# A change to a kernel

A Trainium2 kernel in raw Bass. Each change is traced through the code before it is run; then its result is given, and at the end why.

## The inputs

From the reference program:

~~~python
kernel_name = 'mk_adj_preln_d2_adj_64_a04720'
_drawn_inputs = setup_inputs
def setup_inputs(seed: int = 0):
    np.random.seed(seed)
    _w = jnp.asarray
    def _rec_inputs():
        import jax
        import jax.numpy as jnp
        _gk = jax.random.key(seed)
        x = -0.000929 + 1 * jax.random.normal(jax.random.fold_in(_gk, 1), (8192, 64), jnp.float32)
        _a = jax.random.bernoulli(jax.random.fold_in(_gk, 2), 0.00195312, (8192, 8192))
        _a = jnp.logical_or(_a, jnp.eye(8192, dtype=bool))
        _af = _a.astype(jnp.float32)
        _af = _af * jax.random.uniform(jax.random.fold_in(_gk, 3), (8192, 8192), jnp.float32, 0.05, 1)
        adj = _af
        return x, adj
    x, adj = _rec_inputs()
    def _L0_gnn_setup():
        import jax, jax.numpy as jnp
        import numpy as np
        N = 16384
        F = 64
        O = 64
        key = jax.random.key(seed)
        k1, k2, k3 = jax.random.split(key, 3)
        features = jax.random.normal(k1, (N, F), dtype=jnp.float32)
        adj = jax.random.uniform(k2, (N, N), dtype=jnp.float32)
        W = jax.random.normal(k3, (O, 2 * F), dtype=jnp.float32)
        return {'features': features, 'adj': adj, 'W': W}
    _L0_gnn_all = _L0_gnn_setup()
    _L0_gnn_in = {k: v for k, v in _L0_gnn_all.items() if k in ('W', )}
    del _L0_gnn_all
    def _L1_gnn_setup():
        import jax, jax.numpy as jnp
        import numpy as np
        N, D_IN, D_OUT = (8192, 64, 64)
        MAX_NEIGH = 100
        DECAY = 0.5
        key = jax.random.key(seed)
        k1, k2, k3, k4 = jax.random.split(key, 4)
        stdv = 1.0 / np.sqrt(D_OUT)
        inputs = {'input': jax.random.normal(k1, (N, D_IN), dtype=jnp.float32), 'adj': jax.random.randint(k2, (N, N), 0, 2).astype(jnp.float32), 'weight': jax.random.uniform(k3, (D_IN, D_OUT), minval=-stdv, maxval=stdv, dtype=jnp.float32), 'bias': jax.random.uniform(k4, (D_OUT,), minval=-stdv, maxval=stdv, dtype=jnp.float32)}
        return inputs
    _L1_gnn_all = _L1_gnn_setup()
    _L1_gnn_in = {k: v for k, v in _L1_gnn_all.items() if k in ('weight', 'bias', )}
    del _L1_gnn_all
    return {
        "x": x,
        "adj": adj,
        "L0_gnn_W": _L0_gnn_in["W"],
        "L1_gnn_weight": _L1_gnn_in["weight"],
        "L1_gnn_bias": _L1_gnn_in["bias"],
    }
def setup_inputs(seed=0):
    import zlib
    import numpy as np
    out = dict(_drawn_inputs(seed))
    spreads = {}
    factors = {'L1_gnn_bias': 4.366}
    for name, (base, spread) in spreads.items():
        noise = np.random.default_rng([zlib.crc32(name.encode()), seed]).standard_normal(out[name].shape)
        drawn = base * np.exp(spread * noise) if base else spread * noise
        out[name] = jnp.asarray(drawn.astype(out[name].dtype))
    for name, factor in factors.items():
        out[name] = (out[name] * factor).astype(out[name].dtype)
    return out
~~~

## The kernel

This version passes the check below.

~~~python
from contextlib import ExitStack
import concourse.bass as bass
from concourse import mybir
ALU = mybir.AluOpType
ACT = mybir.ActivationFunctionType
AX_X = mybir.AxisListType.X
RMAX = bass.bass_isa.ReduceOp.max
F32 = mybir.dt.float32
BF16 = mybir.dt.bfloat16
F16 = mybir.dt.float16
U8 = mybir.dt.uint8
I16 = mybir.dt.int16
P = 128
F = 64
CHUNK = 512
STRIP = 2 * CHUNK
TILES = STRIP // P
GROUP = 4
SLOTS = 4
SUMS_AT = 2
MERGE_AT = 3
MAX_NEIGH = 100
EPS = 1e-5
SUPPORT_SCALE = 512.0
LO_SCALE = 2048.0
CODE_UNIT = 128.0
UNSCALE = 2.0 ** (127 - MAX_NEIGH) / SUPPORT_SCALE
PE_SUMS = 2
SQUARES_FROM = 2
DVE_SHARE = 2560
def build_program(nc, x_t, adj_t, w_t, weight, bias, out_t):
    strips, groups = adj_t.shape[0], adj_t.shape[1]
    tiles = groups * GROUP
    blocks = groups // SLOTS
    assert groups % SLOTS == 0 and blocks >= 2 and strips >= 2 and tiles == strips * TILES
    ends = [tiles * e // 64 for e in (64, 56, 48, 32, 16, 0)]
    pieces = [(ends[q + 1], ends[q]) for q in range(5)]
    def direct_blocks(s):
        return min(blocks - 1, s * TILES // (GROUP * SLOTS))
    runs = []
    for s in range(strips):
        if s > 1 and direct_blocks(s) == runs[-1][2]:
            runs[-1][1] = s + 1
        else:
            runs.append([s, s + 1, direct_blocks(s), sum(blocks - direct_blocks(q) for q in range(s)),
                         sum(direct_blocks(q) for q in range(s))])
    stored_in = [blocks - direct_blocks(s) for s in range(strips)]
    stored_before = [sum(stored_in[:s]) for s in range(strips)]
    stored_total = sum(blocks - direct_blocks(s) for s in range(strips))
    direct_total = sum(direct_blocks(s) for s in range(strips))
    BLOCK_TILES = GROUP * SLOTS
    def loop(engine, first, end, body):
        if end - first == 1:
            body(first)
        elif end > first:
            with engine.Fori(first, end) as i:
                body(i)
    codes = nc.dram_tensor("codes", (strips * groups, P, GROUP * STRIP), U8, kind="Internal").ap()
    adj_groups = adj_t.rearrange("s g p c -> (s g) p c")
    with ExitStack() as ctx:
        def sb(name, shape, dt):
            return ctx.enter_context(nc.sbuf_tensor(name, shape, dt))
        def psum(name):
            return ctx.enter_context(nc.psum_tensor(name, [P, CHUNK], F32))
        def sem(name):
            return ctx.enter_context(nc.semaphore(name))
        adj = sb("adj", [P, SLOTS, GROUP * STRIP], F32)
        mask = sb("mask", [P, 2, GROUP, STRIP], BF16)
        code = sb("code", [P, SLOTS, GROUP, STRIP], U8)
        deg_acc = sb("deg_acc", [P, GROUP * STRIP], F32)
        deg_part = sb("deg_part", [P, STRIP], F32)
        x_all = sb("x_all", [P, tiles, F], F32)
        h_wrap = sb("h_wrap", [P, GROUP + tiles, F], F32)
        h_all = h_wrap[:, GROUP:, :]
        h_slot = sb("h_slot", [P, SLOTS, GROUP, F], F32)
        h_strip = sb("h_strip", [P, TILES, F], F32)
        support = sb("support", [P, tiles, 2 * F], F16)
        neigh_t = sb("neigh_t", [P, CHUNK], F32)
        feat_t = sb("feat_t", [P, CHUNK], F32)
        w_direct = sb("w_direct", [P, 2, STRIP], BF16)
        partial_t = sb("partial_t", [P, STRIP], F32)
        t_a = sb("t_a", [P, TILES, F], F32)
        t_b = sb("t_b", [P, TILES, F], F32)
        t_c = sb("t_c", [P, TILES, F], F32)
        st = sb("st", [P, 11, 16], F32)
        ident = sb("ident", [P, P], F32)
        ones = sb("ones", [P, F], F32)
        half_ones = sb("half_ones", [P, 2], F32)
        here = sb("here", [P, P], BF16)
        carry = sb("carry", [P, P], BF16)
        zeros = sb("zeros", [P, CHUNK], BF16)
        w1 = sb("w1", [P, 2, F], F32)
        w2 = sb("w2", [P, 2, F], F32)
        wn = sb("wn", [P, 2, F], F32)
        merge = sb("merge", [P, F], F32)
        bias_bc = sb("bias_bc", [P, F], F32)
        wm = sb("wm", [P, 8], F32)
        pe_sums = w_direct[:].rearrange("p a c -> p (a c)").bitcast(F32)[:, 0:CHUNK]
        rank_ps = [psum("rank_a"), psum("rank_b")]
        l0_ps = psum("l0")
        tr_ps = psum("tr")
        agg_ps = psum("agg")
        sup_ps = psum("sup")
        part_ps = ctx.enter_context(nc.psum_tensor("part", [P, STRIP], F32))
        lin_ps = tr_ps[:]
        deg_ps = sup_ps[:, 0:TILES]
        x_in = [sem(f"x_in{q}") for q in range(len(pieces))]
        par_in = sem("par_in")
        adj_in = [sem(f"adj_in{g}") for g in range(SLOTS)]
        hs_in = sem("hs_in")
        code_out = [sem(f"code_out{g}") for g in range(SLOTS)]
        code_in = [sem(f"code_in{g}") for g in range(SLOTS)]
        out_done = [sem(f"out_done{half}") for half in range(2)]
        last_done = sem("last_done")
        sp_waits = sem("sp_waits")
        pool_chain = sem("pool_chain")
        consts = sem("consts")
        wmax_part = sem("wmax_part")
        wmax_all = sem("wmax_all")
        h_ready = sem("h_ready")
        squares_ready = sem("squares_ready")
        pe_sums_done = sem("pe_sums_done")
        pe_sums_ready = sem("pe_sums_ready")
        mask_ready = sem("mask_ready")
        deg_added = sem("deg_added")
        h_moved = sem("h_moved")
        rank_done = sem("rank_done")
        part_used = sem("part_used")
        relu_done = sem("relu_done")
        l0_done = sem("l0_done")
        neigh_ready = sem("neigh_ready")
        deg_ready = sem("deg_ready")
        ht_ps = sem("ht_ps")
        agg_done = sem("agg_done")
        ht_ready = sem("ht_ready")
        lin_done = sem("lin_done")
        h1_ready = sem("h1_ready")
        h1t_ps = sem("h1t_ps")
        h1t_ready = sem("h1t_ready")
        sup_done = sem("sup_done")
        hi_done = sem("hi_done")
        res_ready = sem("res_ready")
        lo_done = sem("lo_done")
        part_ready = sem("part_ready")
        part_done = sem("part_done")
        x1b_ready = sem("x1b_ready")
        var_ready = sem("var_ready")
        std_ready = sem("std_ready")
        own_done = sem("own_done")
        dve_step = sem("dve_step")
        dec_dve = sem("dec_dve")
        dec_act = sem("dec_act")
        l1_done = sem("l1_done")
        o_act = sem("o_act")
        o_dve = sem("o_dve")
        fin_ps = sem("fin_ps")
        y_ready = sem("y_ready")
        feat_o = [neigh_t, deg_part[:, 0:CHUNK]]
        def mask_at(g, k):
            return mask[:, g % 2, k, :]
        LN_STEPS = 9
        def temporaries(count):
            room = support[:].rearrange("p t f -> p (t f)").bitcast(F32)
            return [room[:, q * count * F:(q + 1) * count * F].rearrange("p (t f) -> p t f", f=F) for q in range(2)]
        block = ctx.enter_context(nc.Block())
        @block.sync
        def _(sp):
            def wait(semaphore, count):
                sp.wait_ge(semaphore, count)
                sp.sem_inc(sp_waits, 1)
            for q, (t0, t1) in enumerate(pieces):
                sp.dma_start(x_all[:, t0:t1, :], x_t[:, t0:t1, :]).then_inc(x_in[q], 16)
                if 1 <= q <= SLOTS:
                    sp.dma_start(adj[:, q - 1, :], adj_groups[q - 1]).then_inc(adj_in[q - 1], 16)
            sp.wait_ge(consts, 1)
            for half in range(2):
                rows = slice(half * F, half * F + F)
                sp.dma_start(w1[rows, half, :], w_t[0:F, :]).then_inc(par_in, 16)
                sp.dma_start(w2[rows, half, :], w_t[F:2 * F, :]).then_inc(par_in, 16)
                sp.dma_start(wn[rows, half, :], weight).then_inc(par_in, 16)
            sp.dma_start(bias_bc[:], bias.partition_broadcast(P)).then_inc(par_in, 16)
            def load_block(s, b):
                for g in range(SLOTS):
                    n = s * groups + b * SLOTS + g
                    wait(mask_ready, n - SLOTS + 1)
                    if not isinstance(n, int) or n >= SLOTS + PE_SUMS:
                        wait(deg_added, n - SLOTS + 1 - PE_SUMS)
                    wait(l0_done, n - SLOTS + 1)
                    sp.dma_start(adj[:, g, :], adj_groups[n]).then_inc(adj_in[g], 16)
            load_block(0, 1)
            sp.wait_ge(h_ready, len(pieces))
            sp.dma_start(h_strip[:], h_all[:, 0:TILES, :]).then_inc(hs_in, 16)
            loop(sp, 2, blocks, lambda b: load_block(0, b))
            with sp.Fori(1, strips) as s:
                load_block(s, 0)
                wait(ht_ps, s)
                sp.dma_start(h_strip[:], h_all[:, bass.ds(s * TILES, TILES), :]).then_inc(hs_in, 16)
                loop(sp, 1, blocks, lambda b: load_block(s, b))
            total = strips * groups
            def load_codes(s, b, stored, before, prefetch):
                for g in range(SLOTS):
                    m = (before + b) * SLOTS + g
                    if prefetch:
                        last = total - SLOTS + g + 1
                        sp.wait_ge(mask_ready, last)
                        sp.wait_ge(deg_added, last - PE_SUMS)
                        sp.wait_ge(l0_done, last)
                    else:
                        wait(dec_dve, m - SLOTS + 1)
                        if not isinstance(m, int) or m >= 2 * SLOTS:
                            wait(dec_act, m + 1 - 2 * SLOTS)
                    sp.dma_start(adj[:, g, 0:STRIP].bitcast(U8), codes[s * groups + (stored * SLOTS - 1 - g) - b * SLOTS]
                                 ).then_inc(code_in[g], 16)
            for q in range(SLOTS):
                sp.wait_ge(code_out[q], 16 * blocks)
            load_codes(0, 0, blocks, 0, True)
            load_codes(0, 1, blocks, 0, False)
            loop(sp, 2, blocks, lambda b: load_codes(0, b, blocks, 0, False))
            for q in range(SLOTS):
                sp.wait_ge(code_out[q], 16 * stored_total)
            for s0, s1, direct, stored0, _ in runs[1:]:
                stored = blocks - direct
                def codes_of(s):
                    before = (s - s0) * stored + stored0
                    load_codes(s, 0, stored, before, False)
                    loop(sp, 1, stored, lambda b: load_codes(s, b, stored, before, False))
                loop(sp, s0, s1, codes_of)
            last = strips - 1
            sp.wait_ge(y_ready, strips)
            sp.dma_start(out_t[:, last * TILES:, :], t_a[:] if last % 2 == 0 else t_c[:]).then_inc(last_done, 16)
            sp.wait_ge(last_done, 16)
        @block.gpsimd
        def _(pool):
            steps = [0]
            def link(ins):
                steps[0] += 1
                ins.then_inc(pool_chain, 1)
                pool.wait_ge(pool_chain, steps[0])
            def diagonal(t, value, base):
                link(nc.gpsimd.affine_select(out=t, in_=t, compare_op=ALU.not_equal, fill=value, base=base,
                                             pattern=[[-1, t.shape[1]]], channel_multiplier=1))
            link(nc.gpsimd.memset(here[:], -1.0))
            link(nc.gpsimd.affine_select(out=here[:], in_=here[:], compare_op=ALU.is_gt, fill=0.0, base=0,
                                         pattern=[[-1, P]], channel_multiplier=1))
            diagonal(here[:], float(MAX_NEIGH), 0)
            link(nc.gpsimd.memset(carry[:], -1.0))
            link(nc.gpsimd.affine_select(out=carry[:], in_=carry[:], compare_op=ALU.is_gt, fill=0.0, base=0,
                                         pattern=[[1, P]], channel_multiplier=-1))
            diagonal(carry[:], -1.0 - MAX_NEIGH, 0)
            for matrix in (zeros, w1, w2, wn, ident, half_ones):
                link(nc.gpsimd.memset(matrix[:], 0.0))
            diagonal(ident[:], 1.0, 0)
            link(nc.gpsimd.memset(ones[:], 1.0))
            for half in range(2):
                link(nc.gpsimd.memset(half_ones[half * F:half * F + F, half:half + 1], 1.0))
            link(nc.gpsimd.memset(merge[:], 0.0))
            diagonal(merge[:], UNSCALE, 0)
            diagonal(merge[:], UNSCALE / LO_SCALE, -F)
            nc.gpsimd.nop().then_inc(consts, 1)
            pool.wait_ge(wmax_part, 1)
            nc.gpsimd.partition_all_reduce(wm[:, 3:4], wm[:, 2:3], P, RMAX).then_inc(wmax_all, 1)
            for s in range(strips - 1):
                pool.wait_ge(y_ready, s + 1)
                pool.dma_start(out_t[:, s * TILES:(s + 1) * TILES, :], t_a[:] if s % 2 == 0 else t_c[:]
                               ).then_inc(out_done[s % 2], 16)
            for half in range(2):
                pool.wait_ge(out_done[half], 16 * ((strips - half) // 2))
        @block.tensor
        def _(pe):
            def rank(s, b, g, k, first, start):
                n = s * groups + b * SLOTS + g
                step = 2 * (GROUP * n + k)
                if k == 0:
                    pe.wait_ge(mask_ready, n + 1)
                for c in range(2):
                    cols = slice(c * CHUNK, (c + 1) * CHUNK)
                    if not (first and start):
                        pe.wait_ge(relu_done, step + c - 1)
                    if not start:
                        prev = mask_at(g, k - 1) if k else mask_at(g + 1, GROUP - 1)
                        nc.tensor.matmul(rank_ps[c][:], carry[:], prev[:, cols], start=False, stop=True,
                                         skip_group_check=True)
                    nc.tensor.matmul(rank_ps[c][:], here[:], mask_at(g, k)[:, cols], start=start, stop=True,
                                     skip_group_check=True).then_inc(rank_done, 1)
            def l0(s, b, g, k, first, start, opening_sums):
                n = s * groups + b * SLOTS + g
                if k == 0:
                    pe.wait_ge(adj_in[g], 16 * (s * blocks + b + 1))
                    pe.wait_ge(h_moved, n + 1)
                if start and not first:
                    pe.wait_ge(neigh_ready, s)
                for c in range(2):
                    cols = slice(k * STRIP + c * CHUNK, k * STRIP + (c + 1) * CHUNK)
                    if opening_sums and g < PE_SUMS:
                        ins = nc.tensor.matmul(agg_ps[F * c:F * c + F, :], ones[:], adj[:, g, cols],
                                               start=g == 0 and k == 0, stop=True, skip_group_check=True)
                        if g == PE_SUMS - 1 and k == GROUP - 1 and c == 1:
                            ins.then_inc(pe_sums_done, 1)
                    ins = nc.tensor.matmul(l0_ps[F * c:F * c + F, :], h_slot[:, g, GROUP - 1 - k, :],
                                           adj[:, g, cols], start=start, stop=True, skip_group_check=True)
                if k == GROUP - 1:
                    ins.then_inc(l0_done, 1)
            def in_half(t):
                return slice((t % 4) * P, (t % 4 + 1) * P)
            def in_pair(t):
                return slice((t // 2) * P, (t // 2 + 1) * P)
            def transposes(nodes):
                for t in range(0, TILES, 2):
                    ins = nc.tensor.matmul(tr_ps[:, in_pair(t)], nodes[:, t:t + 2, :].rearrange("p t f -> p (t f)"), ident[:],
                                           start=True, stop=True)
                return ins
            def pair_products(out, matrix):
                for t in range(0, TILES, 2):
                    ins = nc.tensor.matmul(out[:, t * F:(t + 2) * F], feat_t[:, in_pair(t)],
                                           matrix[:].rearrange("p a f -> p (a f)"), start=True, stop=True)
                return ins
            def end_products(s):
                pe.wait_ge(hs_in, 16 * s)
                ins = transposes(h_strip)
                ins.then_inc(ht_ps, 1)
                pe.wait_ge(neigh_ready, s)
                for t in range(TILES // 2):
                    both = agg_ps[:].rearrange("p (half t f) -> p half t f", half=2, f=F)[:, :, t, :]
                    ins = nc.tensor.matmul(both, neigh_t[:, in_half(t)], w2[:], start=True, stop=True)
                ins.then_inc(agg_done, 1)
            def end_linear(s):
                pe.wait_ge(deg_ready, s)
                if not isinstance(s, int) or s > 1:
                    pe.wait_ge(res_ready, s - 1)
                if isinstance(s, int) and s == 1:
                    pe.wait_ge(pe_sums_ready, 1)
                for t in range(TILES):
                    nc.tensor.matmul(deg_ps[:, t:t + 1], deg_part[:, t * P:(t + 1) * P], ones[:, 0:1],
                                     start=True, stop=True, skip_group_check=True)
                    if isinstance(s, int) and s == 1:
                        nc.tensor.matmul(deg_ps[:, t:t + 1], pe_sums[:, in_half(t)], half_ones[:, t // 4:t // 4 + 1],
                                         start=False, stop=True, skip_group_check=True)
                pe.wait_ge(ht_ready, s)
                ins = pair_products(lin_ps, w1)
                ins.then_inc(lin_done, 1)
            def end_h1t(s):
                pe.wait_ge(h1_ready, s)
                ins = transposes(t_c)
                ins.then_inc(h1t_ps, 1)
            def end_support(s):
                pe.wait_ge(h1t_ready, s)
                ins = pair_products(sup_ps, wn)
                ins.then_inc(sup_done, 1)
            def end_partial(s):
                pe.wait_ge(part_ready, s)
                for c in range(2):
                    nc.tensor.matmul(tr_ps[F * c:F * c + F, :], merge[:], partial_t[:, c * CHUNK:(c + 1) * CHUNK],
                                     start=True, stop=True, skip_group_check=True)
                pe.wait_ge(x1b_ready, s)
                for t in range(TILES // 2):
                    both = t_b[:, 2 * t:2 * t + 2, :].rearrange("p t f -> p (t f)")
                    ins = nc.tensor.matmul(tr_ps[:, in_half(t)], both, ident[:], start=False, stop=True, skip_group_check=True)
                ins.then_inc(part_done, 1)
            end_at = {(0, 0): [end_products], (0, 2): [end_linear], (2, 1): [end_h1t], (2, 3): [end_support, end_partial]}
            def clear_direct():
                for c in range(2):
                    nc.tensor.matmul(part_ps[:, c * CHUNK:(c + 1) * CHUNK], zeros[:, 0:P], zeros[:],
                                     start=True, stop=True, skip_group_check=True).then_inc(part_used, 1)
            def l1_direct(s, b, g, k, opening):
                step = 2 * (GROUP * (s * groups + b * SLOTS + g) + k)
                parts = support_of(b * -BLOCK_TILES + (tiles - 1 - g * GROUP - k))
                for c in range(2):
                    cols = slice(c * CHUNK, (c + 1) * CHUNK)
                    if opening and c == 0:
                        pe.wait_ge(part_ready, s)
                    pe.wait_ge(relu_done, step + c + 1)
                    ins = nc.tensor.matmul(part_ps[:, cols], parts, w_direct[:, k % 2, cols],
                                           start=opening, stop=True, skip_group_check=True)
                ins.then_inc(part_used, 1)
            def support_of(tile):
                return support[:, bass.ds(tile, 1), :].rearrange("p a f -> p (a f)")
            def sweep_block(s, b, first, start, direct=False, open_direct=False):
                for g in range(SLOTS):
                    for k in range(GROUP):
                        opening = start and g == 0 and k == 0
                        rank(s, b, g, k, first, opening)
                        l0(s, b, g, k, first, opening, first and start)
                        if direct:
                            l1_direct(s, b, g, k, open_direct and g == 0 and k == 0)
                        if start and not first:
                            for part in end_at.get((g, k), []):
                                part(s)
            pe.wait_ge(consts, 1)
            for s0, s1, direct, _, _ in runs:
                def strip(s):
                    first = s0 == 0
                    sweep_block(s, 0, first, True)
                    loop(pe, 1, blocks - direct, lambda b: sweep_block(s, b, first, False))
                    if direct:
                        pe.wait_ge(lo_done, s)
                        sweep_block(s, blocks - direct, False, False, True, True)
                        loop(pe, blocks - direct + 1, blocks, lambda b: sweep_block(s, b, False, False, True))
                    elif first:
                        clear_direct()
                loop(pe, s0, s1, strip)
                if s0 == 0:
                    pe.wait_ge(par_in, 16 * 7)
            o_ps = [[rank_ps[0][:], rank_ps[1][:]], [part_ps[:, 0:CHUNK], part_ps[:, CHUNK:STRIP]]]
            end_late = {0: [end_linear], 7: [end_h1t], 9: [end_support, end_partial]}
            def product_group(s, b, g, stored, before, start):
                m = b * SLOTS + (before * SLOTS + g)
                pe.wait_ge(dec_dve, m + 1)
                if not isinstance(m, int) or m >= SLOTS:
                    pe.wait_ge(dec_act, m + 1 - SLOTS)
                w = adj[:, g, 2 * STRIP:4 * STRIP].bitcast(BF16)
                for k in reversed(range(GROUP)):
                    tile = b * BLOCK_TILES + (tiles - stored * BLOCK_TILES + g * GROUP + (GROUP - 1 - k))
                    for c in range(2):
                        ins = nc.tensor.matmul(o_ps[s % 2][c], support_of(tile),
                                               w[:, k * STRIP + c * CHUNK:k * STRIP + (c + 1) * CHUNK],
                                               start=start and g == 0 and k == GROUP - 1, stop=True,
                                               skip_group_check=True)
                ins.then_inc(l1_done, 1)
            def product_block(s, b, stored, before, start):
                if start and s == 1:
                    pe.wait_ge(part_ready, strips)
                elif start:
                    pe.wait_ge(o_act, s - 1)
                    pe.wait_ge(o_dve, s - 1)
                for g in range(SLOTS):
                    product_group(s, b, g, stored, before, start)
                    if start and g == MERGE_AT:
                        merge_parts(s)
            def merge_parts(s):
                pe.wait_ge(o_act, s)
                pe.wait_ge(o_dve, s)
                for c in range(2):
                    ins = nc.tensor.matmul(agg_ps[F * c:F * c + F, :], merge[:], feat_o[c][:], start=True, stop=True)
                ins.then_inc(fin_ps, 1)
            pe.wait_ge(relu_done, 2 * tiles * strips)
            pe.wait_ge(lo_done, strips - 1)
            end_products(strips)
            for m in range(groups):
                if m == groups - TILES // GROUP:
                    pe.wait_ge(lo_done, strips)
                product_group(0, m // SLOTS, m % SLOTS, blocks, 0, m == 0)
                for part in end_late.get(m, []):
                    part(strips)
            for s in range(1, strips):
                product_block(s, 0, stored_in[s], stored_before[s], True)
                loop(pe, 1, stored_in[s], lambda b: product_block(s, b, stored_in[s], stored_before[s], False))
            merge_parts(strips)
        @block.scalar
        def _(act):
            def relu(s, b, g, k):
                n = s * groups + b * SLOTS + g
                step = 2 * (GROUP * n + k)
                for c in range(2):
                    act.wait_ge(rank_done, step + c + 1)
                    nc.scalar.activation(code[:, g, k, c * CHUNK:(c + 1) * CHUNK], rank_ps[c][:], ACT.Relu
                                         ).then_inc(relu_done, 1)
            def relu_direct(s, b, g, k, direct, before):
                step = 2 * (GROUP * (s * groups + b * SLOTS + g) + k)
                nth = (b - (blocks - direct)) * BLOCK_TILES + (g * GROUP + k)
                act.wait_ge(part_used, before * BLOCK_TILES + nth + 1)
                for c in range(2):
                    act.wait_ge(rank_done, step + c + 1)
                    nc.scalar.activation(w_direct[:, k % 2, c * CHUNK:(c + 1) * CHUNK].bitcast(I16), rank_ps[c][:],
                                         ACT.Relu, scale=CODE_UNIT).then_inc(relu_done, 1)
            def store_codes(s, b, g):
                n = s * groups + b * SLOTS + g
                act.wait_ge(relu_done, 2 * GROUP * (n + 1))
                act.dma_start(codes[n], code[:, g].rearrange("p k i -> p (k i)")).then_inc(code_out[g], 16)
            def partial_copy(s, before):
                act.wait_ge(part_used, 2 + before * BLOCK_TILES)
                nc.scalar.activation(partial_t[:], part_ps[:], ACT.Copy).then_inc(part_ready, 1)
            def move_h(s, b, g, first, start):
                n = s * groups + b * SLOTS + g
                if first:
                    tile = tiles - GROUP * (n + 1) if isinstance(n, int) and n < 3 * SLOTS else 0
                    act.wait_ge(h_ready, min(q + 1 for q in range(len(pieces)) if pieces[q][0] <= tile))
                if not (first and start and g < SLOTS):
                    act.wait_ge(l0_done, n - SLOTS + 1)
                wrapped = (tiles - GROUP * g) - b * BLOCK_TILES
                nc.scalar.activation(h_slot[:, g % SLOTS], h_wrap[:, bass.ds(wrapped, GROUP), :], ACT.Copy
                                     ).then_inc(h_moved, 1)
            def neigh_copy(s):
                act.wait_ge(l0_done, s * groups)
                nc.scalar.activation(neigh_t[:], l0_ps[:], ACT.Copy).then_inc(neigh_ready, 1)
            def ht_copy(s):
                act.wait_ge(ht_ps, s)
                nc.scalar.activation(feat_t[:], tr_ps[:], ACT.Relu).then_inc(ht_ready, 1)
            def h1t_copy(s):
                act.wait_ge(h1t_ps, s)
                nc.scalar.activation(feat_t[:], tr_ps[:], ACT.Relu).then_inc(h1t_ready, 1)
            def parts_of(s, part):
                return support[:, bass.ds((s - 1) * TILES, TILES), part * F:(part + 1) * F]
            def std(norm, count):
                act.wait_ge(var_ready, norm)
                nc.scalar.activation(st[:, 4, 0:count], st[:, 3, 0:count], ACT.Sqrt).then_inc(std_ready, 1)
            def x1_std(s):
                std(s + len(pieces), TILES)
            def support_hi(s):
                act.wait_ge(sup_done, s)
                nc.scalar.activation(parts_of(s, 0), sup_ps[:].rearrange("p (t f) -> p t f", f=F), ACT.Copy
                                     ).then_inc(hi_done, 1)
            def support_lo(s):
                act.wait_ge(res_ready, s)
                nc.scalar.activation(parts_of(s, 1), t_a[:], ACT.Copy, scale=LO_SCALE).then_inc(lo_done, 1)
            end_at = {(0, 1): ht_copy, (1, 2): x1_std, (2, 2): h1t_copy, (3, 0): support_hi, (3, 2): support_lo}
            def sweep_block(s, b, first, start, before, stored_before):
                if start and not first:
                    neigh_copy(s)
                for g in range(SLOTS):
                    if not (first and start):
                        act.wait_ge(code_out[g], (stored_before + b) * 16)
                    for k in range(GROUP):
                        relu(s, b, g, k)
                        if k == 2:
                            move_h(s, b, g + 1, first, start)
                        if first and isinstance(b, int) and (b * SLOTS + g, k) in squares_at:
                            piece_squares(squares_at[b * SLOTS + g, k])
                        if first and isinstance(b, int) and (b * SLOTS + g, k) in x_std_at:
                            piece_std(x_std_at[b * SLOTS + g, k])
                        if first and start and g * GROUP + k == PE_SUMS * GROUP:
                            act.wait_ge(pe_sums_done, 1)
                            nc.scalar.activation(pe_sums, agg_ps[:], ACT.Copy, scale=1.0 / F).then_inc(pe_sums_ready, 1)
                        if start and not first:
                            if (g, k) == (1, 1):
                                partial_copy(s, before)
                            if (g, k) in end_at:
                                end_at[g, k](s)
                    store_codes(s, b, g)
            def direct_block(s, b, direct, before):
                for g in range(SLOTS):
                    for k in range(GROUP):
                        relu_direct(s, b, g, k, direct, before)
                        if k == 2:
                            move_h(s, b, g + 1, False, False)
            def piece_squares(q):
                count = pieces[q][1] - pieces[q][0]
                centred, squares = temporaries(count)
                act.wait_ge(dve_step, q * LN_STEPS + 1 - (q - SQUARES_FROM) + 3)
                nc.scalar.activation(squares, centred, ACT.Square).then_inc(squares_ready, 1)
            def piece_std(q):
                std(q + 1, pieces[q][1] - pieces[q][0])
            x_std_at = {(0, 1): 1, (1, 2): 2, (3, 0): 3, (6, 1): 4}
            squares_at = {(1, 0): 2, (2, 2): 3, (5, 2): 4}
            piece_std(0)
            move_h(0, 0, 0, True, True)
            for s0, s1, direct, stored0, direct0 in runs:
                def strip(s):
                    first = s0 == 0
                    before = (s - s0) * direct + direct0
                    stored_before = (s - s0) * (blocks - direct) + stored0
                    sweep_block(s, 0, first, True, before, stored_before)
                    if first:
                        sweep_block(s, 1, True, False, before, stored_before)
                    loop(act, 2 if first else 1, blocks - direct,
                         lambda b: sweep_block(s, b, first, False, before, stored_before))
                    loop(act, blocks - direct, blocks, lambda b: direct_block(s, b, direct, before))
                loop(act, s0, s1, strip)
            neigh_copy(strips)
            partial_copy(strips, direct_total)
            end_late = {6: x1_std, 9: h1t_copy, 11: support_hi, 13: support_lo}
            def sums_out(s, done):
                act.wait_ge(l1_done, done)
                if s > 1:
                    act.wait_ge(fin_ps, s - 1)
                nc.scalar.activation(feat_o[0][:], rank_ps[0][:] if s % 2 else part_ps[:, 0:CHUNK], ACT.Copy
                                     ).then_inc(o_act, 1)
            def decode(b, g, before):
                m = (before + b) * SLOTS + g
                act.wait_ge(code_in[g], (before + b + 1) * 16)
                act.wait_ge(l1_done, m - SLOTS + 1)
                cols = slice(DVE_SHARE, GROUP * STRIP)
                nc.scalar.activation(adj[:, g, 2 * STRIP:4 * STRIP].bitcast(I16)[:, cols],
                                     adj[:, g, 0:STRIP].bitcast(U8)[:, cols], ACT.Copy, scale=CODE_UNIT
                                     ).then_inc(dec_act, 1)
            ht_copy(strips)
            for m in range(SLOTS, groups):
                decode(m // SLOTS, m % SLOTS, 0)
                if m in end_late:
                    end_late[m](strips)
            for s in range(1, strips):
                before = stored_before[s]
                for g in range(SLOTS):
                    decode(0, g, before)
                    if g == SUMS_AT:
                        sums_out(s, before * SLOTS)
                loop(act, 1, stored_in[s], lambda b: [decode(b, g, before) for g in range(SLOTS)])
            sums_out(strips, stored_total * SLOTS)
            for q in range(SLOTS):
                act.wait_ge(code_out[q], 16 * stored_total)
        @block.vector
        def _(dve):
            def per_tile(col, count=TILES):
                return st[:, col, 0:count].unsqueeze(2).to_broadcast([P, count, F])
            def centre(src, centred, count, done):
                nc.vector.tensor_reduce(st[:, 0, 0:count], src, AX_X, ALU.add).then_inc(dve_step, 1)
                dve.wait_ge(dve_step, done + 1)
                nc.vector.tensor_scalar(st[:, 1, 0:count], st[:, 0, 0:count], 1.0 / F, None, ALU.mult).then_inc(dve_step, 1)
                dve.wait_ge(dve_step, done + 2)
                nc.vector.tensor_tensor(centred, src, per_tile(1, count), ALU.subtract).then_inc(dve_step, 1)
            def variance(squares, count, done):
                nc.vector.tensor_reduce(st[:, 2, 0:count], squares, AX_X, ALU.add).then_inc(dve_step, 1)
                dve.wait_ge(dve_step, done + 5)
                nc.vector.tensor_scalar(st[:, 3, 0:count], st[:, 2, 0:count], 1.0 / F, EPS, ALU.mult, ALU.add
                                        ).then_inc(var_ready, 1)
            def statistics(src, centred, squares, count, done):
                centre(src, centred, count, done)
                dve.wait_ge(dve_step, done + 3)
                nc.vector.tensor_tensor(squares, centred, centred, ALU.mult).then_inc(dve_step, 1)
                dve.wait_ge(dve_step, done + 4)
                variance(squares, count, done)
            def root(count, done, norm):
                dve.wait_ge(std_ready, norm)
                nc.vector.reciprocal(st[:, 5, 0:count], st[:, 4, 0:count]).then_inc(dve_step, 1)
                dve.wait_ge(dve_step, done + 6)
                nc.vector.scalar_tensor_tensor(st[:, 6, 0:count], st[:, 3, 0:count], -0.5, st[:, 5, 0:count],
                                               ALU.mult, ALU.mult).then_inc(dve_step, 1)
                dve.wait_ge(dve_step, done + 7)
                nc.vector.tensor_tensor(st[:, 7, 0:count], st[:, 6, 0:count], st[:, 5, 0:count], ALU.mult
                                        ).then_inc(dve_step, 1)
                dve.wait_ge(dve_step, done + 8)
                nc.vector.scalar_tensor_tensor(st[:, 8, 0:count], st[:, 7, 0:count], 1.5, st[:, 5, 0:count],
                                               ALU.add, ALU.mult).then_inc(dve_step, 1)
                dve.wait_ge(dve_step, done + 9)
            def piece_of(q):
                t0, t1 = pieces[q]
                return slice(t0, t1), t1 - t0, temporaries(t1 - t0), q * LN_STEPS + (1 if q > 0 else 0) - max(q - SQUARES_FROM, 0)
            def piece_statistics(q):
                part, count, tmp, done = piece_of(q)
                dve.wait_ge(x_in[q], 16)
                if q < SQUARES_FROM:
                    statistics(x_all[:, part, :], tmp[0], tmp[1], count, done)
                else:
                    centre(x_all[:, part, :], tmp[0], count, done)
            def piece_variance(q):
                part, count, tmp, done = piece_of(q)
                dve.wait_ge(squares_ready, q - SQUARES_FROM + 1)
                variance(tmp[1], count, done - 1)
            def piece_h(q):
                part, count, tmp, done = piece_of(q)
                root(count, done - (1 if q >= SQUARES_FROM else 0), q + 1)
                nc.vector.scalar_tensor_tensor(h_all[:, part, :], tmp[0], 0.0, per_tile(8, count), ALU.max, ALU.mult
                                               ).then_inc(h_ready, 1)
                if q == 0:
                    dve.wait_ge(h_ready, 1)
                    nc.vector.tensor_copy(h_wrap[:, 0:GROUP, :], h_all[:, tiles - GROUP:, :]).then_inc(dve_step, 1)
            def scale_weight(done):
                dve.wait_ge(par_in, 16 * 7)
                both = wn[:].rearrange("p a f -> p (a f)")
                nc.vector.tensor_reduce(wm[:, 0:1], both, AX_X, ALU.max).then_inc(dve_step, 1)
                nc.vector.tensor_reduce(wm[:, 1:2], both, AX_X, ALU.min).then_inc(dve_step, 1)
                dve.wait_ge(dve_step, done + 2)
                nc.vector.scalar_tensor_tensor(wm[:, 2:3], wm[:, 1:2], -1.0, wm[:, 0:1], ALU.mult, ALU.max
                                               ).then_inc(wmax_part, 1)
                dve.wait_ge(wmax_all, 1)
                nc.vector.tensor_scalar(wm[:, 4:5], wm[:, 3:4], 1e-30, None, ALU.max).then_inc(dve_step, 1)
                dve.wait_ge(dve_step, done + 3)
                nc.vector.reciprocal(wm[:, 5:6], wm[:, 4:5]).then_inc(dve_step, 1)
                dve.wait_ge(dve_step, done + 4)
                nc.vector.tensor_scalar(both, both, wm[:, 5:6], SUPPORT_SCALE, ALU.mult, ALU.mult).then_inc(dve_step, 1)
                nc.vector.tensor_scalar(merge[:], merge[:], wm[:, 4:5], None, ALU.mult).then_inc(dve_step, 1)
            setup_done = len(pieces) * LN_STEPS + 1 - (len(pieces) - SQUARES_FROM) + 6
            END_STEPS = 6 + LN_STEPS
            def masks(s, b, g, first, start):
                n = s * groups + b * SLOTS + g
                dve.wait_ge(adj_in[g], 16 * (s * blocks + b + 1))
                if not (first and start and g < 2):
                    dve.wait_ge(rank_done, 2 * GROUP * (n - 1) + 2)
                nc.vector.tensor_scalar(mask[:, g % 2].rearrange("p k i -> p (k i)"), adj[:, g, :], 0.0, None,
                                        ALU.not_equal).then_inc(mask_ready, 1)
            def row_sums(s, b, g, first, start):
                n = s * groups + b * SLOTS + g
                if start and g == (PE_SUMS if first else 0):
                    if not first:
                        dve.wait_ge(deg_ready, s)
                    nc.vector.tensor_copy(deg_acc[:], adj[:, g, :]).then_inc(deg_added, 1)
                else:
                    dve.wait_ge(deg_added, n - PE_SUMS)
                    nc.vector.tensor_tensor(deg_acc[:], deg_acc[:], adj[:, g, :], ALU.add).then_inc(deg_added, 1)
            def base(s):
                return setup_done + (s - 1) * END_STEPS
            def fold(s):
                dve.wait_ge(deg_added, s * groups - PE_SUMS)
                half = GROUP * STRIP // 2
                nc.vector.tensor_tensor(deg_acc[:, 0:half], deg_acc[:, 0:half], deg_acc[:, half:], ALU.add
                                        ).then_inc(dve_step, 1)
                dve.wait_ge(dve_step, base(s) + 1)
                nc.vector.tensor_tensor(deg_part[:], deg_acc[:, 0:STRIP], deg_acc[:, STRIP:half], ALU.add
                                        ).then_inc(deg_ready, 1)
            def x1_sum(s):
                own = x_all[:, bass.ds((s - 1) * TILES, TILES), :]
                at = base(s)
                dve.wait_ge(lin_done, s)
                nc.vector.tensor_scalar(st[:, 9, 0:TILES], deg_ps[:, 0:TILES], 1.0, None, ALU.add).then_inc(dve_step, 1)
                dve.wait_ge(dve_step, at + 2)
                nc.vector.reciprocal(st[:, 10, 0:TILES], st[:, 9, 0:TILES]).then_inc(dve_step, 1)
                dve.wait_ge(dve_step, at + 3)
                nc.vector.tensor_tensor(t_a[:], agg_ps[:].rearrange("p (t f) -> p t f", f=F), per_tile(10), ALU.mult
                                        ).then_inc(dve_step, 1)
                dve.wait_ge(dve_step, at + 4)
                nc.vector.tensor_tensor(t_b[:], t_a[:], lin_ps.rearrange("p (t f) -> p t f", f=F), ALU.add
                                        ).then_inc(dve_step, 1)
                dve.wait_ge(dve_step, at + 5)
                nc.vector.tensor_tensor(t_a[:], t_b[:], own, ALU.add).then_inc(dve_step, 1)
            def x1_statistics(s):
                dve.wait_ge(dve_step, base(s) + 6)
                statistics(t_a[:], t_b[:], t_c[:], TILES, base(s) + 6)
            def h1_part(s):
                root(TILES, base(s) + 6, s + len(pieces))
                nc.vector.tensor_tensor(t_c[:], t_b[:], per_tile(8), ALU.mult).then_inc(h1_ready, 1)
                dve.wait_ge(h1_ready, s)
                nc.vector.tensor_tensor(t_b[:].rearrange("p (t half) f -> p half t f", half=2),
                                        t_a[:].rearrange("p (half t) f -> p half t f", half=2),
                                        bias_bc[:].unsqueeze(1).unsqueeze(1).to_broadcast([P, 2, TILES // 2, F]), ALU.add
                                        ).then_inc(x1b_ready, 1)
            def residue(s):
                dve.wait_ge(hi_done, s)
                dve.wait_ge(x1b_ready, s)
                nc.vector.tensor_tensor(t_a[:], sup_ps[:].rearrange("p (t f) -> p t f", f=F),
                                        support[:, bass.ds((s - 1) * TILES, TILES), 0:F], ALU.subtract
                                        ).then_inc(res_ready, 1)
                dve.wait_ge(part_done, s)
                nc.vector.tensor_copy(x_all[:, bass.ds((s - 1) * TILES, TILES), :].rearrange("p t f -> p (t f)"), tr_ps[:]
                                      ).then_inc(own_done, 1)
            def sweep_block(s, b, first, start):
                end = start and not first
                for g in range(SLOTS):
                    if end and g == 2:
                        x1_sum(s)
                        x1_statistics(s)
                    masks(s, b, g, first, start)
                    if end and g == 0:
                        fold(s)
                    if end and g == 2:
                        h1_part(s)
                    row_sums(s, b, g, first, start)
                    if end and g == 3:
                        residue(s)
            piece_statistics(0)
            piece_h(0)
            masks(0, 0, 0, True, True)
            piece_statistics(1)
            masks(0, 0, 1, True, True)
            piece_h(1)
            piece_statistics(2)
            masks(0, 0, 2, True, True)
            piece_variance(2)
            piece_h(2)
            masks(0, 0, 3, True, True)
            piece_statistics(3)
            row_sums(0, 0, 2, True, True)
            piece_variance(3)
            masks(0, 1, 0, True, False)
            piece_h(3)
            row_sums(0, 0, 3, True, True)
            masks(0, 1, 1, True, False)
            piece_statistics(4)
            row_sums(0, 1, 0, True, False)
            masks(0, 1, 2, True, False)
            piece_variance(4)
            row_sums(0, 1, 1, True, False)
            piece_h(4)
            masks(0, 1, 3, True, False)
            row_sums(0, 1, 2, True, False)
            row_sums(0, 1, 3, True, False)
            loop(dve, 2, blocks, lambda b: sweep_block(0, b, True, False))
            scale_weight(setup_done - 6)
            with dve.Fori(1, strips) as s:
                sweep_block(s, 0, False, True)
                loop(dve, 1, blocks, lambda b: sweep_block(s, b, False, False))
            fold(strips)
            end_late = {3: x1_sum, 5: x1_statistics, 7: h1_part, 12: residue}
            def sums_out(s, done):
                dve.wait_ge(l1_done, done)
                if s > 1:
                    dve.wait_ge(fin_ps, s - 1)
                nc.vector.tensor_copy(feat_o[1], rank_ps[1][:] if s % 2 else part_ps[:, CHUNK:STRIP]).then_inc(o_dve, 1)
            def result(s):
                dve.wait_ge(fin_ps, s)
                if s > 2:
                    dve.wait_ge(out_done[(s - 1) % 2], (s - 1) // 2 * 16)
                nc.vector.tensor_tensor(t_a[:] if s % 2 else t_c[:], agg_ps[:].rearrange("p (t f) -> p t f", f=F),
                                        x_all[:, bass.ds((s - 1) * TILES, TILES), :], ALU.add).then_inc(y_ready, 1)
            def decode(b, g, before, empty):
                m = (before + b) * SLOTS + g
                dve.wait_ge(code_in[g], (before + b + 1) * 16)
                if not empty:
                    dve.wait_ge(l1_done, m - SLOTS + 1)
                cols = slice(0, GROUP * STRIP if empty else DVE_SHARE)
                nc.vector.tensor_scalar(adj[:, g, 2 * STRIP:4 * STRIP].bitcast(I16)[:, cols],
                                        adj[:, g, 0:STRIP].bitcast(U8)[:, cols], CODE_UNIT, None, ALU.mult
                                        ).then_inc(dec_dve, 1)
            for m in range(groups):
                decode(m // SLOTS, m % SLOTS, 0, m < SLOTS)
                if m in end_late:
                    end_late[m](strips)
            dve.wait_ge(own_done, strips)
            for s in range(1, strips):
                before = stored_before[s]
                for g in range(SLOTS):
                    decode(0, g, before, False)
                    if g == SUMS_AT:
                        sums_out(s, before * SLOTS)
                if stored_in[s] > 1:
                    decode(1, 0, before, False)
                    decode(1, 1, before, False)
                    result(s)
                    decode(1, 2, before, False)
                    decode(1, 3, before, False)
                    loop(dve, 2, stored_in[s], lambda b: [decode(b, g, before, False) for g in range(SLOTS)])
                else:
                    result(s)
            sums_out(strips, stored_total * SLOTS)
            result(strips)
def kernel(x, adj, L0_gnn_W, L1_gnn_weight, L1_gnn_bias):
    import numpy as np
    import concourse.bacc as bacc
    from concourse.bass_utils import run_bass_kernel_spmd
    x, adj = np.asarray(x), np.asarray(adj)
    n = x.shape[0]
    strips, tiles = n // STRIP, n // P
    adj_t = adj.reshape(strips, STRIP, tiles // GROUP, GROUP, P)[:, :, ::-1, ::-1, :]
    arrays = {
        "x_t": np.ascontiguousarray(x.reshape(tiles, P, F).transpose(1, 0, 2)),
        "adj_t": np.ascontiguousarray(adj_t.transpose(0, 2, 4, 3, 1)).reshape(strips, tiles // GROUP, P, GROUP * STRIP),
        "w_t": np.ascontiguousarray(np.asarray(L0_gnn_W).T),
        "weight": np.ascontiguousarray(L1_gnn_weight),
        "bias": np.ascontiguousarray(L1_gnn_bias),
    }
    nc = bacc.Bacc("TRN2", target_bir_lowering=False, num_devices=1)
    args = [nc.dram_tensor(k, a.shape, mybir.dt.from_np(a.dtype), kind="ExternalInput").ap() for k, a in arrays.items()]
    args.append(nc.dram_tensor("out_t", (P, tiles, F), F32, kind="ExternalOutput").ap())
    build_program(nc, *args)
    result = run_bass_kernel_spmd(nc, [arrays], core_ids=[0])
    out = result.results[0]["out_t"].reshape(2, F, strips, CHUNK).transpose(2, 0, 3, 1)
    return np.ascontiguousarray(out).reshape(n, F)
~~~

## The check

Each version is built for the chip and then run in the instruction-level simulator with its race detector on. The run must end, and the outputs must be finite and agree with the reference within bounds. A version can fail by a data race, a semaphore race, a deadlock, NaN or inf, wrong values, a read of memory that it has not written, or a refusal by the build. The simulator fills memory that was never written with NaN and refuses most reads of bytes that still belong to an earlier tile.

## Change 1, to the kernel above

~~~diff
--- before.py
+++ after.py
@@ -19,6 +19,7 @@
 SLOTS = 4
 SUMS_AT = 2
 MERGE_AT = 3
+RESULT_AT = 1
 MAX_NEIGH = 100
 EPS = 1e-5
 SUPPORT_SCALE = 512.0
@@ -798,18 +799,19 @@
                 before = stored_before[s]
                 for g in range(SLOTS):
                     decode(0, g, before, False)
+                    if g == RESULT_AT and stored_in[s - 1] == 1 and s > 1:
+                        result(s - 1)
                     if g == SUMS_AT:
                         sums_out(s, before * SLOTS)
                 if stored_in[s] > 1:
-                    decode(1, 0, before, False)
-                    decode(1, 1, before, False)
-                    result(s)
-                    decode(1, 2, before, False)
-                    decode(1, 3, before, False)
+                    for g in range(SLOTS):
+                        decode(1, g, before, False)
+                        if g == RESULT_AT:
+                            result(s)
                     loop(dve, 2, stored_in[s], lambda b: [decode(b, g, before, False) for g in range(SLOTS)])
-                else:
-                    result(s)
             sums_out(strips, stored_total * SLOTS)
+            if stored_in[strips - 1] == 1:
+                result(strips - 1)
             result(strips)
 def kernel(x, adj, L0_gnn_W, L1_gnn_weight, L1_gnn_bias):
     import numpy as np
~~~

### Trace

1. The diff, in order.
 - `RESULT_AT = 1`: a new constant, read only in the vector engine's last loop.
 - First vector hunk: after `decode(0, g, before, False)` at g == 1, `result(s - 1)` runs if `stored_in[s - 1] == 1 and s > 1`. It touches `agg_ps`, `x_all`, `t_a`/`t_c`, and the semaphores `fin_ps`, `out_done`, `y_ready`.
 - `stored_in[s] > 1` branch: four written-out decodes become a loop with `result(s)` after g == 1.
 - The `else: result(s)` is removed.
 - Tail: after `sums_out(strips, ...)`, `result(strips - 1)` is issued if `stored_in[strips - 1] == 1`, then `result(strips)`.
 - No buffer, shape or operand is new, so there is no space or legality question.

2. Numbers. N = 8192 gives tiles 64, strips 8, groups 16, blocks 4. `direct_blocks(s)` = min(3, 8s // 16) gives 0,0,1,1,2,2,3,3. So `stored_in` = 4,4,3,3,2,2,1,1, `stored_before` = 0,4,8,11,14,16,18,19 and `stored_total` = 20. The strips with a single stored block are s = 6 and s = 7.

3. The loop over s = 1..5. Each has `stored_in[s] > 1`, so the new inner loop issues decode(1,0), decode(1,1), result(s), decode(1,2), decode(1,3), as the old lines did. The new first condition looks at `stored_in[0..4]`, none of which is 1, so nothing is added. These strips keep their instruction stream unchanged.

4. Trip s = 6. `stored_in[5]` is 2, so nothing is added at g == 1. The stream is decode(0,0..2), sums_out(6, 72), decode(0,3). result(6) no longer follows here. Result(5) was issued in trip 5, before sums_out(6), so the order of those two stands.

5. Trip s = 7. `stored_in[6]` is 1, so the stream is decode(0,0), decode(0,1), result(6), decode(0,2), sums_out(7, 76), decode(0,3). Is each result issued exactly once and in order? The tail gives sums_out(8, 80), result(7), result(8). The results run 1,2,...,8, each once, so `y_ready` reaches 8, and the consumers of `t_a` and `t_c` see the order that they expect.

6. Can result(6) hang where it now stands? It waits for `fin_ps` 6, which comes from `merge_parts(6)` on the tensor engine after group 3 of product_block(6).
 - That needs `dec_dve` up to m = 18*4+3 = 75, so 76 increments. All were issued by the end of trip 6.
 - It also needs `o_dve` 6 from sums_out(6) and `o_act` 6, both issued earlier on their queues. Neither depends on result(6).
 - The `out_done[1]` wait is (5 // 2) * 16 = 32, met by the pool's stores for s = 1 and s = 3, which follow y_ready 2 and 4.
 - So there is no cycle.

7. Is `agg_ps` still protected for result(6)? The next writer is `merge_parts(7)`, which first does `pe.wait_ge(o_dve, s)` with s = 7. The seventh `o_dve` increment comes from the tensor_copy in sums_out(7), issued after result(6) on the same vector queue. The Trainium skill's PSUM page says the VectorE queue is strict FIFO. The read of `agg_ps` by result(6) is therefore before that increment, and this place closes.

8. Is `agg_ps` protected for result(7)? The same chain is applied at the tail.
 - `merge_parts(strips)` is `pe.wait_ge(o_act, 8)`, `pe.wait_ge(o_dve, 8)`, then two `matmul(agg_ps[F * c:F * c + F, :], merge[:], feat_o[c][:], start=True, ...)`.
 - The eighth `o_dve` increment is on the tensor_copy of sums_out(8).
 - In the changed code result(7) is issued after sums_out(8), so that increment says nothing about the read by result(7).
 - `o_act` 8 comes from the scalar engine's sums_out(8), which waits for `l1_done` 80 and `fin_ps` 7, and nothing about `y_ready`.

9. Does any other wait hold `merge_parts(8)` back until result(7) has read? Between product_block(7) and `merge_parts(8)` the tensor engine has no wait on `y_ready` or `out_done`. The last product group waits on `dec_dve` and `dec_act` 80, issued before sums_out(8). The only vector completion which the tensor engine sees last is sums_out(8) itself. So `agg_ps` is read by result(7) with `agg_ps[:].rearrange(...)` on the vector engine while `merge_parts(8)` writes all 128 partitions and all 512 columns of the same bank.

10. Does result(7)'s own wait help? It waits for `fin_ps` 7, which sums_out(8) already waited for through `fin_ps, s - 1`. It therefore starts right behind the tensor_copy, just as that copy's increment releases the tensor engine. There is no ordering in either direction. The PSUM page warns that TensorE writing and VectorE reading one bank and quadrant together is a collision with wrong data. The values would also be those of strip 8 for part of strip 7, if the matmul lands first.

11. Remaining places.
 - `feat_o[1]` is rewritten by sums_out(8) after `fin_ps` 7, so merge_parts(7) has read it.
 - result(7) writes `t_a`, and waits for `out_done[0]` at 3 * 16 = 48, the stores for s = 0, 2, 4, which are released by y_ready 1, 3, 5.
 - result(8) writes `t_c` after `out_done[1]` 48, the stores for s = 1, 3, 5. The third needs y_ready 6, from result(6) in trip 7.
 - `fin_ps` has one incrementing engine and `y_ready` one, so no wait can be met by a different increment source.
 - All waits resolve, so no hang.

12. Weighing. Moving result(6) to the next trip is safe because it stays ahead of sums_out(7). Moving result(7) behind sums_out(8) removes the edge by which `o_dve` 8 covered the read of `agg_ps`. The missing order holds on every schedule, since it is a matter of program order and waits. Wrong values could follow, but the race detector meets the unordered `agg_ps` read and write first. The forecast is a data race in the PSUM bank of `agg_ps`, between result(7) and merge_parts(8).

Verdict before the run: it fails with a data race (chance of passing: 3 in 100).

### Result

The version failed with a data race.

~~~text
PsumBankConflict: PSUM bank conflict (core 0): PE WRITE(agg) and the earlier DVE READ(agg) both use PSUM bank 4, partitions 0-31, and nothing orders them: the earlier instruction is DVE instruction #577 and engine PE is only synchronized with DVE instructions through #576.
Prior Instruction I-10746 : DVE TensorTensor wait:S[out_done0]>=48 out=[dt.float32@t_a_set:[[512, 128], [1, 512]]] in=[dt.float32@agg_set:[[512, 128], [1, 512]], dt.float32@x_all_set+3072:[[4096, 128], [1, 512]]] op=AluOpType.add  update:S[y_ready]++1
Current Instruction I-6394 :  PE Matmult wait:S[o_dve]>=8 out=[dt.float32@agg_set:[[512, 64], [1, 512]]] in=[dt.float32@neigh_t_set:[[512, 128], [1, 512]], dt.float32@merge_set:[[64, 128], [1, 64]]] start_tensor_calc=True stop_tensor_calc=True tile_size=(128, 64) tile_position=(0, 0) 
~~~

## Trying a fix

Steps 8 to 10 found this fault: DVE instruction #577 is `result(7)`, with `out_done0` 48. #576 is the copy whose `o_dve` 8 releases PE's `merge_parts(8)` onto `agg`. The tail must issue `result(strips - 1)` before `sums_out(strips, ...)`; the delay past the last decodes stays.

~~~diff
--- before.py
+++ after.py
@@ -810,7 +810,7 @@
                             result(s)
                     loop(dve, 2, stored_in[s], lambda b: [decode(b, g, before, False) for g in range(SLOTS)])
-            sums_out(strips, stored_total * SLOTS)
             if stored_in[strips - 1] == 1:
                 result(strips - 1)
+            sums_out(strips, stored_total * SLOTS)
             result(strips)
 def kernel(x, adj, L0_gnn_W, L1_gnn_weight, L1_gnn_bias):
~~~

It should pass. `o_dve` 8 now follows the read of `agg_ps` by `result(7)`, so `merge_parts(8)` is ordered behind it. The new risk is a hang: `result(7)` needs `fin_ps` 7, which rests on `o_act` 7, `o_dve` 7 and decodes up to 80, all issued earlier, and on `out_done[0]` 48 from stores released by `y_ready` 1, 3 and 5. `result(6)` already precedes `sums_out(7)`, so no second place has the slip. Chance of passing: 96 in 100.

The patched version passed the check.

The run confirms that the race is gone and that nothing hangs, in the simulator only, since the patched version was not run on a chip. The patch cures the fault and adds no wait. The cause says "the delay past the last decodes stays", but the passing kernel already issued `result(7)` after `decode(0, 3)`. So `result(7)` is back in its old place, and of the reordering only the later `result(6)` remains.

## Why change 1 failed

An increment on one vector compute instruction covers the vector reads issued before it, not one issued after. The rule comes from the code and the message. In the passing kernel the `else: result(s)` kept the read ahead of the last `sums_out`. The skill's PSUM page measures overlapping TensorE writes and VectorE reads in one bank and quadrant as a `PSUM_COLLISION` with wrong data. Not run on a chip.

The trace in hindsight. Step 8 decided it, and step 9's conclusion that no other PE wait covers the read holds. The message bears out step 10: the `fin_ps` wait of result(7) does not order it against `merge_parts(8)`.

Recounted: `stored_in` 4,4,3,3,2,2,1,1, total 20, `l1_done` 80, and the `out_done` waits 32, 48, 48 all hold. One count in step 9 is false: the last product group, m = 79, waits for `dec_dve` 80 but for `dec_act` 76, since the code says `pe.wait_ge(dec_act, m + 1 - SLOTS)`; the step's conclusion stands without it.

Steps 6 and 11 found no hang; the printed result shows a stop at the race, and the patched version ran through.

To carry over. When a compute instruction's read is moved past an instruction on its engine whose semaphore increment releases the next writer of the same bytes or PSUM bank, check that the writer is still ordered behind an increment of that read itself or of a compute instruction or drain issued after it on that engine, the last strip's tail included.
